# A change to a kernel

A Trainium2 kernel in raw Bass. Each change is traced through the code before it is run; then its result is given, and at the end why.

## The inputs

From the reference program:

~~~python
kernel_name = 'mk_xattn_seq_d4_seqx_r8_132c3b'
~~~

The reference program's inputs, by name, type and shape:

~~~text
x: float32 [16, 56, 256]
ctx_1024: float32 [16, 1500, 128]
pos_1xS: int32 [1, 56]
mask_BxS_ik0: int32 [16, 56]
mask_BxS2_bk0: bool [16, 1500]
L0_xattn_ln_in_w: float32 [256]
L0_xattn_ln_post_attn_w: float32 [256]
L0_xattn_ln_post_cross_w: float32 [256]
L0_xattn_v_qkv: float32 [256, 768]
L0_xattn_l_qkv: float32 [256, 768]
L0_xattn_v_dense: float32 [256, 256]
L0_xattn_l_dense: float32 [256, 256]
L0_xattn_cq_w: float32 [256, 128]
L0_xattn_ckv_w: float32 [128, 256]
L0_xattn_cdense_w: float32 [128, 256]
L0_xattn_v_gate: float32 [256, 688]
L0_xattn_v_up: float32 [256, 688]
L0_xattn_v_down: float32 [688, 256]
L0_xattn_l_gate: float32 [256, 688]
L0_xattn_l_up: float32 [256, 688]
L0_xattn_l_down: float32 [688, 256]
L1_xattn_W_mem: float32 [256, 128]
L1_xattn_W_gate: float32 [256, 512]
L1_xattn_b_gate: float32 [256]
L1_xattn_norm_w: float32 [256]
L2_xattn_ln_q_g: float32 [256]
L2_xattn_ln_q_b: float32 [256]
L2_xattn_Wq: float32 [256, 1024]
L2_xattn_Wkv: float32 [128, 2048]
L2_xattn_Wo: float32 [1024, 256]
L2_xattn_attn_gate: float32 [1]
L2_xattn_ln_ff_g: float32 [256]
L2_xattn_ln_ff_b: float32 [256]
L2_xattn_W1: float32 [256, 1024]
L2_xattn_W2: float32 [1024, 256]
L2_xattn_ff_gate: float32 [1]
L3_xattn_ln_q_g: float32 [256]
L3_xattn_ln_q_b: float32 [256]
L3_xattn_Wq: float32 [256, 1024]
L3_xattn_Wkv: float32 [128, 2048]
L3_xattn_Wo: float32 [1024, 256]
L3_xattn_attn_gate: float32 [1]
L3_xattn_ln_ff_g: float32 [256]
L3_xattn_ln_ff_b: float32 [256]
L3_xattn_W1: float32 [256, 1024]
L3_xattn_W2: float32 [1024, 256]
L3_xattn_ff_gate: float32 [1]
~~~

## The kernel

This version passes the check below. Parts that the changes do not touch are left out, as marked.

~~~python
from contextlib import ExitStack
import numpy as np
import concourse.bass as bass
from concourse import mybir
F32 = mybir.dt.float32
BF16 = mybir.dt.bfloat16
F16 = mybir.dt.float16
I32 = mybir.dt.int32
U8 = mybir.dt.uint8
ALU = mybir.AluOpType
ACT = mybir.ActivationFunctionType
AX_X = mybir.AxisListType.X
P = 128
B, S, D = 16, 56, 256
T = B * S
HT = T // 2
HB = B // 2
KD = D // P
# ... lines 19 to 23 left out
TK = CK // KT
HEADS = 16
# ... lines 26 to 35 left out
QG = 4
GR = P // QG
GC = HEADS // QG * S
# ... lines 39 to 42 left out
SHIFT = UP * UP
STACKED = 16 * 3 * QG
QP = 64
# ... lines 46 to 52 left out
def constants():
    ident = np.eye(P, dtype=np.float32)
    mean = np.full((P, P), 1.0 / D, np.float32)
# ... lines 56 to 146 left out
def half(h):
    return slice(h * HT, (h + 1) * HT)
def build(nc, a, out):
    ctx = ExitStack()
    with ctx:
# ... lines 152 to 155 left out
        def sem(name):
            if name not in sems:
                sems[name] = ctx.enter_context(nc.semaphore(name))
            return sems[name]
# ... lines 160 to 163 left out
        bank = [psum[:, i, :] for i in range(8)]
        const = sb("const", [P, nconst])
        K = {n: const[:, s:e] for n, (s, e) in where.items()}
        ident, mean = K["ident"], K["mean"]
        vec = sb("vec", [P, len(VECTORS), KD])
        gates = sb("gates", [P, 4])
        eps6, eps5 = sb("eps6", [P, 1]), sb("eps5", [P, 1])
        X = sb("X", [P, KD, T])
        XN = sb("XN", [P, KD, T])
        XA = sb("XA", [P, KD, T])
        XB = sb("XB", [P, KD, T])
        std = sb("std", [P, T])
# ... lines 176 to 180 left out
        R = sb("R", [P, B * HEADS * S])
# ... lines 182 to 223 left out
        z_sum = [XN[:, k, :] for k in range(2)]
        z_qh = pe_q[0][:, 0:T // 2].bitcast(F16)
        z_ql = pe_q[0][:, T // 2:T].bitcast(F16)
        z_dh, z_dl = (t[:, :, :].rearrange("p k t -> p (k t)").bitcast(F16)
                      .rearrange("p (b h s) -> p b h s", b=B, h=4) for t in (XB, XN))
        cmax, nnew, ddec, alpha, rsum = (sb(n, [P, 4]) for n in ("cmax", "nnew", "ddec", "alpha", "rsum"))
# ... lines 230 to 234 left out
        y_diag_all = XN[:, 1, :].bitcast(BF16)
        y_diag = [y_diag_all[:, p * QH:(p + 1) * QH] for p in range(2)]
        y_wide = XN[:, 0, 0:QH]
# ... lines 238 to 258 left out
        z_raw = XA[:, 0, 0:2 * GC].rearrange("p (x h s) -> p x h s", x=2, h=4)
        z_half = XA[:, 0, 2 * GC:3 * GC].rearrange("p (x h s) -> p x h s", x=2, h=2)
        z_few = XA[:, 0, 3 * GC:3 * GC + 2 * S].rearrange("p (x s) -> p x s", x=2)
# ... lines 262 to 282 left out
        QS = R[:, 0:7168].bitcast(F16).rearrange("p (g b n) -> p g b n", b=B, g=QG)
        KS = R[:, 7168:7168 + 4 * NK].bitcast(F16).rearrange("p (s g k) -> p s g k", s=2, g=QG)
# ... lines 285 to 288 left out
        def vector(name, k, l=None):
            return vec[:, VECTORS.index(name), k:k + 1]
# ... lines 291 to 293 left out
        def wait_alone(eng, name, value):
            eng.wait_ge(sem(name), value)
            eng.sem_inc(sem("waits_alone"), 1)
# ... lines 297 to 301 left out
        def emptied(eng, tag):
            n, bk, engine, count, old = ev.at[tag]
            eng.wait_ge(sem("emptied_" + engine), count)
        def take(eng, tag):
            n, bk, engine, count, old = ev.at[tag]
            eng.wait_ge(sem("acc_ready"), n + 1)
            return bank[bk]
# ... lines 309 to 347 left out
            if b == 0 and t < 2:
                at = (2 * t + 2, 2 * t + 3)
            else:
                at = (4 + t,)
            return [(b + 1 + k // UNITS, k % UNITS) for k in at if b + 1 + k // UNITS < B]
# ... lines 353 to 358 stand in the diff
        SUMS = NT - 3
        ADDED = NT - SUMS
        KR = 3 * GR + QG
        HALF = HEADS * S // 2
        PARTS = 2 * KT
# ... lines 364 to 392 left out
        def _(sp):
            def load(dst, src, name):
                sp.dma_start(dst, src).then_inc(sem(name), 16)
            load(ints[:, :], a["token_types"], "masks_in")
            load(posi[0:S, :], a["positions"], "masks_in")
            load(masku[0:B, :].bitcast(I32), a["mask"], "masks_in")
            load(masktu[0:TK, :].bitcast(I32), a["maskT"], "masks_in")
            load(const[:, :], a["const"], "const_in")
            load(vec[:, :, :], a["vectors"], "const_in")
            load(gates[:, :], a["gates"], "const_in")
            load(X[:, :, :], a["xT"].rearrange("(k p) t -> p k t", p=P), "x_in")
            load(w_qkv[:, 0], a["v_qkv"].rearrange("(k p) m -> p k m", p=P), "qkv_in")
            load(w_qkv[:, 1], a["l_qkv"].rearrange("(k p) m -> p k m", p=P), "qkv_in")
            load(w_dense[:, 0], a["v_dense"].rearrange("(k p) m -> p k m", p=P), "att_in")
            load(w_dense[:, 1], a["l_dense"].rearrange("(k p) m -> p k m", p=P), "att_in")
            load(w_cq, a["cq"].rearrange("(k p) m -> p k m", p=P), "att_in")
            load(w_ck, a["ck"], "att_in")
            load(w_cv, a["cv"], "att_in")
            load(w_cd, a["cdense"], "att_in")
            for x, n in enumerate(("v_gate", "l_gate", "v_up", "l_up")):
                load(w_gu[:, x], a[n].rearrange("(k p) m -> p k m", p=P), "mlp_in")
            full = (MT - 1) * P
            for x, n in enumerate(("v_down", "l_down")):
                load(w_down[:, x, 0:MT - 1], a[n][0:full, :].rearrange("(k p) m -> p k m", p=P), "mlp_in")
                load(w_down[0:MR, x, MT - 1], a[n][full:MLP, :], "mlp_in")
            def chunk(b, c, slot, name):
                load(ctxT[slot][:, :], a["ctxT"][:, bass.ds(b * NK + c * CK, CK)], name)
                load(ctxN[slot][0:TK, :, :].rearrange("p t c -> p (t c)"),
                     a["ctx"][bass.ds((b * CHUNKS + c) * TK, TK), :], name)
            def z_context(b):
                load(z_ctx[b % 2], a["ctxT"][:, b * NK:(b + 1) * NK], f"z_ctx{b % 2}")
            def stack_keys(b):
                sp.wait_ge(sem("z_kl"), PIECES * (b + 1))
                for g in range(QG):
                    for j, src in enumerate((z_kh[b % 2], z_kh[b % 2], z_kl[b % 2])):
                        load(KS[j * GR:(j + 1) * GR, b % 2, g, :], src[g * GR:(g + 1) * GR, :], f"z_stack{b % 2}")
            z_context(0)
            z_context(1)
            sp.wait_ge(sem("sa_out"), HB + 1)
            sp.wait_ge(sem("table_parts"), 1)
            load(bias_rows[:, :], biasb[0:B, :], "bias_kept")
            load(KS[3 * GR:KR].rearrange("p s g k -> p (s g k)"), a["shift"], "z_shift_rows")
# ... lines 435 to 444 stand in the diff
                    z_context(b + 2)
                if b + 1 < B:
                    if b > 0:
                        sp.wait_ge(sem("z_scores"), NT * b)
                    stack_keys(b + 1)
            emptied(sp, ("cdense", 1, 1))
            load(m_w, a["m_w"].rearrange("(k p) m -> p k m", p=P), "m_in")
            load(m_wT, a["m_wT"], "m_in")
            load(m_gate, a["m_gate"].rearrange("(k p) m -> p k m", p=P), "m_in")
            def attention_weights(l):
                load(x_wq, a["x_wq"][bass.ds(l, 1)].rearrange("o (k p) m -> p (o k) m", p=P), "xatt_in")
                src = a["x_wkT"][bass.ds(l, 1)].rearrange("o (m j d) c -> j d (o m) c", j=2, d=HDX)
                for j in range(2):
                    load(x_wkT[HDX * j:HDX * (j + 1)], src[j], "xatt_in")
                load(x_wv, a["x_wv"][bass.ds(l, 1)].rearrange("o p m -> p (o m)"), "xatt_in")
                load(x_wo, a["x_wo"][bass.ds(l, 1)].rearrange("o (k p) m -> p (o k) m", p=P), "xatt_in")
            attention_weights(0)
            def two_contexts(b, p):
                for j in range(2):
                    load(m_ctxT[p][j], a["ctxT"][:, bass.ds((2 * b + j) * NK, NK)], f"m_ctx{p}")
# ... lines 465 to 475 left out
            for l in range(2):
                def first_chunk(b, s, mask):
                    c = entry(sp, T_LIST + b, CHUNKS - 1)
                    chunk(b, c, s, f"x2_in{s}")
                    if mask:
                        load(y_mask[0:PR, s, 0:CK], bias_rows[b:b + 1, bass.ds(c * CK, CK)].to_broadcast([PR, CK]),
# ... lines 482 to 487 left out
                if l == 0:
                    sp.wait_ge(sem("block_done"), 1)
                else:
                    emptied(sp, ("ff2", 0, 1, 1))
                load(x_w1, a["x_w1"][bass.ds(l, 1)].rearrange("o (k p) m -> p (o k) m", p=P), "xff_in")
                load(x_w2, a["x_w2"][bass.ds(l, 1)].rearrange("o (k p) m -> p (o k) m", p=P), "xff_in")
# ... lines 494 to 509 left out
            for h in range(2):
                emptied(sp, ("ff2", 1, h, KD - 1))
                sp.dma_start(dst[:, :, half(h)], X[:, :, half(h)]).then_inc(sem("out_done"), 16)
            sp.wait_ge(sem("out_done"), 32)
        @block.gpsimd
        def _(pool):
            nc.gpsimd.memset(small[:, :], 0.0)
            nc.gpsimd.memset(eps6[:, :], 1e-6)
# ... lines 518 to 529 left out
            def stage_tokens(i, p):
                pool.wait_ge(sem("sa_vT"), i + 1)
                for bb in range(2):
                    t0 = i * PR + bb * S
                    for m in range(2):
                        last = nc.gpsimd.tensor_tensor(
# ... lines 536 to 538 left out
                last.then_inc(sem("sa_staged"), 1)
# ... lines 540 to 586 left out
                if b > 0:
                    pool.wait_ge(sem("z_done"), b)
                nc.gpsimd.tensor_tensor(z_few, z_half[:, :, 0, :], z_half[:, :, 1, :], ALU.add)\
                    .then_inc(sem("z_one_each"), 1)
            def quotient(b):
                pool.wait_ge(sem("z_inverted"), b + 1)
                nc.gpsimd.tensor_tensor(XA[:, 1, b * S:(b + 1) * S], z_few[:, 0, :], z_few[:, 1, :], ALU.mult)\
                    .then_inc(sem("z_done"), 1)
            for b in range(B):
                if b > 0:
                    divide(b - 1)
                if b > 1:
                    pool.wait_ge(sem("z_added"), ADDED * (b - 1))
                for t in range(1, SUMS + 1):
                    pool.wait_ge(sem("z_probs"), NT * b + t + 1 + 2)
                    if t > 1:
                        pool.wait_ge(sem("z_sums"), SUMS * b + t - 1)
                    first = z_p[0] if t == 1 else z_sum[b % 2]
                    nc.gpsimd.tensor_tensor(z_sum[b % 2][0:TK, :], first[0:TK, :], z_p[t % 4][0:TK, :], ALU.add)\
                        .then_inc(sem("z_sums"), 1)
# ... lines 607 to 664 left out
        def _(act):
            for x, c in CFG.items():
                act.sem_inc(sem(x + "_expd"), 2)
                act.sem_inc(sem(x + "_pT"), 2)
                act.sem_inc(sem(x + "_rows"), 2 * c["rounds"])
            act.sem_inc(sem("x2_expd"), 3)
            act.sem_inc(sem("x2_out"), 2)
            act.sem_inc(sem("sa_out"), 1)
            act.sem_inc(sem("m_rows"), 1)
            act.wait_ge(sem("const_in"), 48)
            nc.scalar.activation(gates[:, :], gates[:, :], ACT.Tanh).then_inc(sem("gates_ready"), 1)
# ... lines 676 to 681 left out
            def roots(tag, eps):
                for h in range(2):
                    act.wait_ge(sem(tag + "_var"), h + 1)
                    nc.scalar.activation(std[:, half(h)], bank[6 + h][:, 0:HT], ACT.Sqrt,
                                         bias=eps[:, :]).then_inc(sem(tag + "_std"), 1)
            def square(tag, l, h):
                act.wait_ge(sem(tag + "_centred"), 2 * l + h + 1)
                nc.scalar.activation(XB[:, :, half(h)], XN[:, :, half(h)], ACT.Square).then_inc(sem(tag + "_sq"), 1)
            def root(tag, l, h):
                act.wait_ge(sem(tag + "_var"), 2 * l + h + 1)
                nc.scalar.activation(std[:, half(h)], bank[5 + 2 * h][:, 0:HT], ACT.Sqrt, bias=eps5[:, :])\
# ... lines 693 to 696 left out
            def high_query(h, head, l):
                src = take(act, ("qk", l, h, head))
                nc.scalar.activation(y_q[:, HB * h:HB * (h + 1), 0, head * S:(head + 1) * S],
                                     src[:, 0:HT].rearrange("p (b s) -> p b s", b=HB), ACT.Copy, scale=UP)\
                    .then_inc(sem("q_high"), 1)
            squares("n1", lambda e, h: e.wait_ge(sem("x_in"), 16), X)
            roots("n1", eps6)
            act.sem_inc(sem("sa_pT"), 1)
            def sa_stage(i, p):
# ... lines 706 to 708 left out
                for d in range(2):
                    last = nc.scalar.activation(s_v[p][:, :, :, d, 0:S].rearrange("p b m s -> p m b s"), tokens(4),
                                                ACT.Copy)
                last.then_inc(sem("sa_staged_qv"), 1)
            def sa_exps(i, p):
                act.wait_ge(sem("sa_shifted"), i + 1)
                nc.scalar.activation(s_p[p], s_p[p], ACT.Exp, scale=float(HD0) ** -0.5).then_inc(sem("sa_exp"), 1)
            def sa_turned(i, p):
                act.wait_ge(sem("sa_turned"), i + 1 + 2)
                act.wait_ge(sem("sa_ctx"), i + 1)
                for j in range(2):
                    last = nc.scalar.activation(s_pT[p][:, 4 * j:4 * j + 4, :],
                                                bank[3 + j][:, :].rearrange("p (r q) -> p r q", r=4), ACT.Copy)
                last.then_inc(sem("sa_pT"), 1)
            def sa_attended(i):
                act.wait_ge(sem("sa_ctx"), i + 1 + 2)
                dst = XN[:, :, bass.ds(i * PR, PR)].rearrange("p m (b q) -> p m b q", b=2)
                nc.scalar.activation(dst, bank[5][:, 0:4 * S].rearrange("p (b m q) -> p m b q", b=2, m=2), ACT.Copy)\
                    .then_inc(sem("sa_out"), 1)
            def sa_turn(i, p, first=False, last=False, behind=True):
                if behind:
                    sa_stage(i + 2, p)
                if not last:
# ... lines 732 to 747 left out
            sa_turn(HB - 1, 1, last=True, behind=False)
            sa_attended(HB - 1)
            squares("n2", lambda e, h: emptied(e, ("dense0", h, 1)), X)
            roots("n2", eps6)
            act.sem_inc(sem("z_probs"), 2)
            def shifts(b):
                act.wait_ge(sem("z_turned"), b + 1)
                turned = bank[7][3 * GR:KR, 0:GC].rearrange("p (g n) -> p g n", g=1).to_broadcast([QG, QG, GC])
                nc.scalar.activation(QS[3 * GR:KR, :, b, :], turned, ACT.Copy, scale=1.0 / SHIFT)\
                    .then_inc(sem("z_shifts"), 1)
            def high_keys(b, c, bk=7):
                act.wait_ge(sem("z_k"), PIECES * b + c + 1)
                if b > 1 and c == 0:
                    act.wait_ge(sem(f"z_stack{b % 2}"), STACKED * (b // 2))
                    act.wait_ge(sem("z_unit"), UNITS * (b - 1))
                nc.scalar.activation(z_kh[b % 2][:, c * PC:(c + 1) * PC], bank[bk][:, 0:PC], ACT.Copy, scale=UP)\
                    .then_inc(sem("z_kh"), 1)
            def values(b, c, bk=7):
# ... lines 766 to 768 left out
                nc.scalar.activation(z_v[b % 2][0:TK, 4 * c:4 * c + 4, :],
                                     bank[bk][0:TK, :].rearrange("p (t c) -> p t c", t=4), ACT.Copy)\
                    .then_inc(sem("z_values"), 1)
            def exps(b, t):
# ... lines 773 to 776 left out
                    act.wait_ge(sem("z_sums"), SUMS * b + max(t - 4, 1))
                elif b > 0 and t < SUMS - 7:
                    act.wait_ge(sem("z_pv"), g - 3)
                    act.wait_ge(sem("z_sums"), SUMS * (b - 1) + 8 + t)
# ... lines 781 to 783 left out
                nc.scalar.activation(z_p[t % 4][0:TK, :].rearrange("p (k n) -> p k n", k=2), psum[0:TK, s:s + 2, 0:2 * GC],
                                     ACT.Exp, scale=float(CHD0) ** -0.5 / (UP * UP)).then_inc(sem("z_probs"), 1)
            def evacuate(b):
# ... lines 787 to 789 left out
                nc.scalar.activation(z_raw.rearrange("p x h s -> p (x h s)"), bank[6][:, 0:2 * GC], ACT.Copy)\
# ... lines 791 to 793 left out
            for h in range(2):
                emptied(act, ("cq", h))
            for h in range(4):
                last = nc.scalar.activation(z_dh[:, :, h, :], XA[:, 0, :].rearrange("p (b s) -> p b s", b=B), ACT.Copy,
                                            scale=K["quad"][:, h:h + 1])
# ... lines 799 to 804 stand in the diff
            exps(0, 0)
            for b in range(B):
                for t in range(NT):
                    if t == 0 and b > 0:
                        evacuate(b - 1)
# ... lines 810 to 822 left out
            def attention(x, l, total):
# ... lines 824 to 826 left out
                def exps(e0, u):
# ... lines 828 to 832 left out
                    nc.scalar.activation(alpha[0:M, q:q + 1], ddec[0:M, q:q + 1], ACT.Exp)
                    nc.scalar.activation(probs[u % 2][0:M, :], bank[u % 2][0:M, 0:CK], ACT.Exp,
# ... lines 835 to 885 left out
            squares("n3", lambda e, h: emptied(e, ("cdense", h, 1)), X)
            roots("n3", eps6)
            for h in range(2):
                for m in range(MT):
                    emptied(act, ("gate", h, m))
                    g = XN[0:P if m < MT - 1 else MR, m % 2, half(h)]
                    nc.scalar.activation(g, g, ACT.Silu).then_inc(sem("silu"), 1)
            for h in range(2):
                copy(("q1", h), XA[:, 0, half(h)], scale=float(D) ** -0.5)
# ... lines 895 to 898 left out
            for h in range(2):
                for m in range(KD):
                    copy(("mgate", h, m), XN[:, m, half(h)], func=ACT.Sigmoid, bias=vector("L1_xattn_b_gate", m))
            squares("n4", lambda e, h: e.wait_ge(sem("fused"), h + 1), XN)
            roots("n4", eps6)
# ... lines 904 to 916 left out
            square("nq", 0, 0)
            root("nq", 0, 0)
            for l in range(2):
                queries(l, 0, {0: lambda: square("nq", l, 1), 2: lambda: root("nq", l, 1)})
                queries(l, 1, {})
                def exps(u, b, c):
                    t, g = u // 2, u % 2
                    nc.scalar.activation(y_pT[t][0:TK, g * HALF:(g + 1) * HALF], bank[2 + u % 3][0:TK, 0:HALF], ACT.Exp,
                                         bias=y_bias[0:TK, bass.ds(b * NT + c * KT + t, 1)], scale=1.0 / SHIFT)\
                        .then_inc(sem("x2_expd"), 1)
                following = [None]
                def step(b, s, nxt, nxt2, nxt3, several):
# ... lines 929 to 937 left out
                    def extra(x, i):
                        c = entry(act, T_LIST + i * B + b, CHUNKS - 1)
                        extra_step(act, x, 22)
                        nc.scalar.activation(y_alpha[0:PR, :], y_step[0:PR, :], ACT.Exp, scale=1.0 / SHIFT)\
                            .then_inc(sem("x2_extra"), 1)
                        for u in range(PARTS):
                            extra_step(act, x, 29 + 3 * u)
                            t, g = u // 2, u % 2
                            nc.scalar.activation(y_pT[t][0:TK, g * HALF:(g + 1) * HALF], bank[2 + u % 3][0:TK, 0:HALF],
                                                 ACT.Exp, bias=y_bias[0:TK, bass.ds(b * NT + c * KT + t, 1)],
                                                 scale=1.0 / SHIFT).then_inc(sem("x2_extra"), 1)
# ... lines 949 to 960 left out
                hidden(l, 1, {2: lambda: square("nq", 1, 0), 3: lambda: root("nq", 1, 0)} if l == 0 else {})
        @block.vector
        def _(dve):
            for x in CFG:
                dve.sem_inc(sem(x + "_added"), 4)
            dve.sem_inc(sem("x2_rowmax"), 2)
            dve.sem_inc(sem("x2_den"), 1)
            dve.sem_inc(sem("x2_dsum"), 2)
            V = nc.vector
            step = [0, 0]
            def then(ins):
                step[1] += 1
                ins.then_inc(sem("dve_step"), 1)
                dve.wait_ge(sem("dve_step"), step[0] + step[1])
# ... lines 975 to 980 left out
            then(V.tensor_scalar(is1, ints, 1.0, None, ALU.is_equal))
            is1v, vmv = is1.rearrange("p (b s) -> p b s", b=B), vm[:, :].rearrange("p (b s) -> p b s", b=B)
            V.tensor_tensor(vmv[:, :, 0:S - 1], is1v[:, :, 0:S - 1], is1v[:, :, 1:S], ALU.mult)
            then(V.memset(vmv[:, :, S - 1:S], 0.0))
            def weigh(tag, w):
                for h in range(2):
                    for k in range(KD):
                        last = V.tensor_scalar(XN[:, k, half(h)], X[:, k, half(h)], vector(w, k), None, ALU.mult)
                    last.then_inc(sem(tag + "_ready"), 1)
            def inverse_roots(tag):
                for h in range(2):
                    dve.wait_ge(sem(tag + "_std"), h + 1)
                    then(V.reciprocal(std[:, half(h)], std[:, half(h)]))
            def normalise(tag, src, dst, w):
                for h in range(2):
                    dve.wait_ge(sem(tag + "_std"), h + 1)
                    then(V.reciprocal(std[:, half(h)], std[:, half(h)]))
                    for k in range(KD):
                        last = V.scalar_tensor_tensor(dst[:, k, half(h)], src[:, k, half(h)], vector(w, k),
                                                      std[:, half(h)], ALU.mult, ALU.mult)
                    last.then_inc(sem(tag + "_ready"), 1)
            def by_expert(tag, h):
                for k in range(KD):
                    last = V.tensor_tensor(XA[:, k, half(h)], XN[:, k, half(h)], vm[:, half(h)], ALU.mult)
                then(last)
                for k in range(KD):
                    last = V.tensor_tensor(XB[:, k, half(h)], XN[:, k, half(h)], XA[:, k, half(h)], ALU.subtract)
                last.then_inc(sem(tag), 1)
            def add_to_x(tag, m, h, gate=None):
                src = take(dve, tag)
                if gate is None:
                    inc_empty(V.tensor_tensor(X[:, m, half(h)], X[:, m, half(h)], src[:, 0:HT], ALU.add))
                else:
                    inc_empty(V.scalar_tensor_tensor(X[:, m, half(h)], src[:, 0:HT], gate, X[:, m, half(h)],
# ... lines 1015 to 1021 left out
            def leave(h, m):
                src = take(dve, ("qkv", h, m))
                inc_empty(V.tensor_tensor(qkv[:, m, half(h)], src[:, 0:HT], std[:, half(h)], ALU.mult))
# ... lines 1025 to 1027 left out
            then(V.tensor_scalar(posf[0:S, :], posi[0:S, :], float(S - 1), 0.0, ALU.min, ALU.max))
# ... lines 1029 to 1032 left out
            then(V.tensor_copy(maskf[0:B, :], masku[0:B, :]))
# ... lines 1034 to 1045 left out
            for j in range(CHUNKS):
                is_j, numbered = small[0:B, 20:24], small[0:B, 24:28]
                then(V.tensor_scalar(is_j, place, float(j), None, ALU.is_equal))
                then(V.tensor_tensor(is_j, is_j, go, ALU.mult))
                for c in range(CHUNKS):
                    last = V.tensor_scalar(numbered[:, c:c + 1], is_j[:, c:c + 1], float(c), None, ALU.mult)
                then(last)
                then(V.tensor_reduce(small[0:B, 16 + j:17 + j], numbered, AX_X, ALU.add))
            then(V.tensor_scalar(maskf[0:B, :], maskf[0:B, :], -1.0, BIG, ALU.add, ALU.mult))
            V.tensor_scalar(biasb[0:B, :], maskf[0:B, :], any1, None, ALU.mult)
            then(V.tensor_scalar(small[:, 30:31], small[:, 4:5], D * float(HDX) ** -0.5, None, ALU.mult))
# ... lines 1057 to 1059 left out
            for m in range(3 * KD):
                leave(1, m)
                if m == SETUP_AT:
# ... lines 1063 to 1068 left out
                    then(V.tensor_copy(masktf[0:TK, :], masktu[0:TK, :]))
                    then(V.tensor_scalar(masktf[0:TK, :], masktf[0:TK, :], -1.0, BIG / 0.125, ALU.add, ALU.mult))
                    then(V.tensor_tensor(y_bias[0:TK, :].rearrange("p (b t) -> p b t", b=B),
# ... lines 1072 to 1076 left out
            for h in range(2):
                for m in range(2 * KD):
                    src = take(dve, ("turn", h, m))
                    V.tensor_tensor(by_seq(XN[:, m % 2, half(h)]), by_seq(src[:, 0:HT]), bs(sinT), ALU.mult)
                    then(V.tensor_tensor(by_seq(qkv[:, m, half(h)]), by_seq(qkv[:, m, half(h)]), bs(cosT), ALU.mult))
                    inc_empty(V.tensor_tensor(qkv[:, m, half(h)], qkv[:, m, half(h)], XN[:, m % 2, half(h)], ALU.add))
            dve.sem_inc(sem("sa_masked"), 1)
            dve.sem_inc(sem("sa_vbd"), 1)
# ... lines 1085 to 1087 left out
            def sa_shift(i, p, count):
                dve.wait_ge(sem("sa_scores"), i + 1)
                dve.wait_ge(sem("sa_turned"), i + 1)
                for m in range(2):
                    last = V.tensor_tensor(s_p[p][:, 8 * m:8 * m + 8, :],
# ... lines 1093 to 1095 left out
                last.then_inc(sem("sa_masked"), 1)
# ... lines 1097 to 1102 left out
                for j in range(2):
                    src = bank[2][QP * j:QP * j + QP, :].rearrange("p (b r i d) -> p b r i d", b=2, r=PAIRS, i=2)
                    last = V.tensor_copy(s_vbd[p][QP * j:QP * j + QP, :, :, HD0 * j:HD0 * j + HD0], src[:, :, :, j, :])
                last.then_inc(sem("sa_vbd"), 1)
            def sa_divide(i, p, count):
# ... lines 1108 to 1110 left out
                V.reciprocal(s_inv, s_sum).then_inc(sem("dve_step"), 1)
# ... lines 1112 to 1132 left out
            for h in range(2):
                src = take(dve, ("cq", h))
                inc_empty(V.scalar_tensor_tensor(XA[:, 0, half(h)], src[:, 0:HT], UP, std[:, half(h)],
                                                 ALU.mult, ALU.mult))
            def low_keys(b, c, bk=7):
                dve.wait_ge(sem("z_kh"), PIECES * b + c + 1)
                if b > 1 and c == 0:
                    dve.wait_ge(sem(f"z_stack{b % 2}"), STACKED * (b // 2))
                at = slice(c * PC, (c + 1) * PC)
                V.scalar_tensor_tensor(z_kl[b % 2][:, at], bank[bk][:, 0:PC], UP, z_kh[b % 2][:, at],
                                       ALU.mult, ALU.subtract).then_inc(sem("z_kl"), 1)
            def maximum(b, k, lo=4):
                c, i = k // QG, k % QG
# ... lines 1146 to 1156 left out
            def invert(b):
                dve.wait_ge(sem("z_one_each"), b + 1)
                V.reciprocal(z_few[:, 1, :], z_few[:, 1, :]).then_inc(sem("z_inverted"), 1)
            for h in range(2):
                emptied(dve, ("cq", h))
            then(V.tensor_copy(z_qh, XA[:, 0, :]))
            then(V.tensor_tensor(z_ql, XA[:, 0, :], z_qh, ALU.subtract))
            for h in range(4):
                last = V.tensor_scalar(z_dl[:, :, h, :], z_ql.rearrange("p (b s) -> p b s", b=B),
                                       K["quad"][:, h:h + 1], None, ALU.mult)
            last.then_inc(sem("z_low"), 1)
# ... lines 1168 to 1190 left out
            def attention(x, l, total):
# ... lines 1192 to 1194 left out
                def maximum(p, e0, u):
                    g, q, j = e0 * n + u, u % 4, u % n
                    dve.wait_ge(sem(x + "_scores"), g + 2)
                    V.tensor_reduce(cmax[0:M, q:q + 1], bank[u % 2][0:M, 0:CK], AX_X, ALU.max, negate=True)\
# ... lines 1199 to 1201 left out
                    V.tensor_tensor(nnew[0:M, q:q + 1], cmax[0:M, q:q + 1], old, ALU.min)
                    V.scalar_tensor_tensor(ddec[0:M, q:q + 1], cmax[0:M, q:q + 1], old, old,
# ... lines 1204 to 1235 left out
                def attend(b, p, before, behind):
# ... lines 1237 to 1239 left out
                    V.reciprocal(rl[p][0:M, 0:n], lsum[p][0:M, 0:n]).then_inc(sem(x + "_inverse"), 1)
# ... lines 1241 to 1250 left out
            then(V.tensor_tensor(std_v, std[:, :], vm[:, :], ALU.mult))
            then(V.tensor_tensor(std_l, std[:, :], std_v, ALU.subtract))
            for h in range(2):
                for m in range(MT):
                    r = P if m < MT - 1 else MR
                    g = XN[0:r, m % 2, half(h)]
                    src = take(dve, ("gate", h, m))
                    inc_empty(V.tensor_tensor(g, src[0:r, 0:HT], std[0:r, half(h)], ALU.mult))
                    src = take(dve, ("up", h, m))
                    dve.wait_ge(sem("silu"), MT * h + m + 1)
                    then(V.tensor_tensor(g, g, src[0:r, 0:HT], ALU.mult))
# ... lines 1262 to 1266 left out
            attention("x1", 0, None)
            for h in range(2):
                for m in range(KD):
                    emptied(dve, ("mgate", h, m))
                    then(V.tensor_tensor(XN[:, m, half(h)], XN[:, m, half(h)], XA[:, m, half(h)], ALU.mult))
# ... lines 1272 to 1281 stand in the diff
                dve.wait_ge(sem(tag + "_mean"), 2 * l + h + 1)
                for k in range(KD):
                    last = V.tensor_tensor(XN[:, k, half(h)], X[:, k, half(h)], bank[4 + 2 * h][:, 0:HT], ALU.subtract)
                last.then_inc(sem(tag + "_centred"), 1)
            def inverse_root(tag, l, h, part):
                dve.wait_ge(sem(tag + "_std"), 2 * l + h + 1)
                at = slice(h * HT + part * HT // 2, h * HT + (part + 1) * HT // 2)
                then(V.reciprocal(std[:, at], std[:, at]))
            def scale(tag, l, h, g, b):
                for k in range(KD):
                    last = V.tensor_tensor(XN[:, k, half(h)], XN[:, k, half(h)], std[:, half(h)], ALU.mult)
                then(last)
                for k in range(KD):
                    last = V.tensor_scalar(XN[:, k, half(h)], XN[:, k, half(h)], xvec(g, k, l), xvec(b, k, l),
                                           ALU.mult, ALU.add)
                last.then_inc(sem(tag + "_ready"), 1)
            def norm(tag, l, h, g, b):
                centre(tag, l, h)
                for part in range(2):
                    inverse_root(tag, l, h, part)
                scale(tag, l, h, g, b)
            def queries(l, h, between):
                for m in range(XT + 1):
                    if m < XT:
                        src = take(dve, ("q", l, h, m))
                        some = (anys[:, HB * h:HB * (h + 1)].rearrange("p (b o) -> p b o", o=1).to_broadcast([P, HB, S]))
                        inc_empty(V.tensor_tensor(by_seq(XA[:, m % 2, half(h)]), by_seq(src[:, 0:HT]), some, ALU.mult))
# ... lines 1309 to 1317 left out
            def projected(l, h, between):
# ... lines 1319 to 1325 left out
                for m in range(KD):
                    dve.wait_ge(sem("wo_ready"), 4 * l + 2 * h + m + 1)
                    V.scalar_tensor_tensor(X[:, m, half(h)], bank[4 + 2 * h + m][:, 0:HT], gates[:, 2 * l:2 * l + 1],
                                           X[:, m, half(h)], ALU.mult, ALU.add).then_inc(sem("attended"), 1)
                dve.wait_ge(sem("attended"), 4 * l + 2 * h + 2)
            def fed_forward(l, h):
# ... lines 1332 to 1338 stand in the diff
                queries(l, 1, {})
                def maximum(b, p, j):
                    wait_at(dve, "x2_scores", PAIRS * (l * B + b) + j + 1)
                    V.tensor_reduce(y_max[p][0:PR, j:j + 1], bank[j % 2][0:PR, 0:CK], AX_X, ALU.max)\
                        .then_inc(sem("x2_rowmax"), 1)
# ... lines 1344 to 1355 left out
                def invert(k, g):
                    part = y_den[:, bass.ds(k, 1), g * HALF // 2:(g + 1) * HALF // 2].rearrange("p b n -> p (b n)")
                    V.reciprocal(part, part).then_inc(sem("x2_inverted"), 1)
# ... lines 1359 to 1367 left out
                def batch(b, s, nxt, nxt2, nxt3, several):
# ... lines 1369 to 1381 left out
                    def extra(x, i):
# ... lines 1383 to 1395 left out
                        for g in range(2):
                            half_g = slice(g * HALF, (g + 1) * HALF)
                            V.tensor_copy(y_wide[:, half_g], bank[2 + g][:, 0:HALF])
                            last = V.tensor_tensor(y_sum[0:TK, half_g], y_sum[0:TK, half_g], bank[2 + g][0:TK, 0:HALF],
                                                   ALU.mult)
                        last.then_inc(sem("x2_extra"), 1)
                        extra_step(dve, x, 27)
                        for g in range(2):
                            half_g = slice(g * HALF, (g + 1) * HALF)
                            last = V.tensor_tensor(y_sofar[:, half_g], bank[5 + g][:, 0:HALF], y_wide[:, half_g], ALU.mult)
                        last.then_inc(sem("x2_extra"), 1)
# ... lines 1407 to 1423 left out
                projected(l, 1, {1: lambda: centre("nf", l, 0), 4: lambda: inverse_root("nf", l, 0, 0),
                                 5: lambda: inverse_root("nf", l, 0, 1), 6: lambda: scale("nf", l, 0, 2, 3)})
                norm("nf", l, 1, 2, 3)
                fed_forward(l, 0)
                if l == 0:
                    norm("nq", 1, 0, 0, 1)
                fed_forward(l, 1)
        @block.tensor
        def _(pe):
            pe.sem_inc(sem("x2_pv"), PARTS)
            pe.sem_inc(sem("x2_extra"), 1)
            for x, c in CFG.items():
                pe.sem_inc(sem(x + "_scores"), 1)
                pe.sem_inc(sem(x + "_turned"), 2)
                pe.sem_inc(sem(x + "_pv"), 2)
                pe.sem_inc(sem(x + "_oT"), 2 * c["rounds"])
            for name in ("sa_vT", "sa_turned", "sa_ctx"):
                pe.sem_inc(sem(name), 2)
            def product(tag, parts):
                n, bk, engine, count, old = ev.at[tag]
                if old is not None:
                    emptied(pe, old)
                for i, (w, m) in enumerate(parts):
                    mm = pe.matmul(bank[bk][0:w.shape[-1], 0:HT], w, m, start=(i == 0), stop=(i == len(parts) - 1))
# ... lines 1448 to 1450 left out
            def average(tag, what, src, ready, sq=None):
                for h in range(2):
                    ready(h)
                    for k in range(KD):
                        mm = pe.matmul(bank[6 + h][:, 0:HT], mean, sq[h][:, k] if sq else src[:, k, half(h)], start=(k == 0),
                                       stop=(k == KD - 1))
                    mm.then_inc(sem(tag + what), 1)
            def variance(tag):
                average(tag, "_var", XB, lambda h: pe.wait_ge(sem(tag + "_sq"), h + 1),
                        sq0 if tag in ("n1", "n2", "n3") else None)
            def half_mean(tag, h):
                for k in range(KD):
                    mm = pe.matmul(bank[4 + 2 * h][:, 0:HT], mean, X[:, k, half(h)], start=(k == 0), stop=(k == KD - 1))
                mm.then_inc(sem(tag + "_mean"), 1)
            def half_variance(tag, l, h):
                pe.wait_ge(sem(tag + "_sq"), 2 * l + h + 1)
                for k in range(KD):
                    mm = pe.matmul(bank[5 + 2 * h][:, 0:HT], mean, XB[:, k, half(h)], start=(k == 0), stop=(k == KD - 1))
                mm.then_inc(sem(tag + "_var"), 1)
            pe.wait_ge(sem("const_in"), 48)
            variance("n1")
            pe.wait_ge(sem("qkv_in"), 32)
            for h in range(2):
                pe.wait_ge(sem("experts1"), h + 1)
                for m in range(3 * KD):
                    product(("qkv", h, m), [(features(w_qkv[:, x, k], m), src[:, k, half(h)])
                                            for x, src in enumerate((XA, XB)) for k in range(KD)])
# ... lines 1478 to 1483 left out
                    pe.matmul(bank[4][:, PR:PR + B], mean, R[:, 13880:13880 + B], start=True, stop=True)
# ... lines 1485 to 1544 left out
            for h in range(2):
                pe.wait_ge(sem("experts2"), h + 1)
                for m in range(KD):
                    product(("dense0", h, m), [(features(w_dense[:, x, k], m), src[:, k, half(h)])
                                               for x, src in enumerate((XA, XB)) for k in range(KD)])
            variance("n2")
            for h in range(2):
                pe.wait_ge(sem("n2_ready"), h + 1)
                product(("cq", h), [(w_cq[:, k], XN[:, k, half(h)]) for k in range(KD)])
            def keys(b, c, side, bk=7):
# ... lines 1555 to 1562 left out
                at = slice(side * (PC // 2), (side + 1) * (PC // 2))
                mm = pe.matmul(bank[bk][:, at], w_ck, z_ctx[b % 2][:, c * PC:(c + 1) * PC][:, at], start=True, stop=True)
                if side == 1:
                    mm.then_inc(sem("z_k"), 1)
            def values(b, c, side, bk=7):
# ... lines 1568 to 1573 left out
                for j in range(2 * side, 2 * side + 2):
                    t = 4 * c + j
                    mm = pe.matmul(bank[bk][0:TK, j * C:(j + 1) * C], z_ctx[b % 2][:, t * TK:(t + 1) * TK], w_cv,
# ... lines 1577 to 1579 left out
            def unit(b, k, lo=4):
                c, i = k // QG, k % QG
# ... lines 1582 to 1587 left out
                for j in range(2):
                    g = 2 * (i // 2) + j
                    at = slice(g * GR, (g + 1) * GR)
                    mm = pe.matmul(bank[lo + j][0:PR, 0:PC],
                                   z_dh[at, b, 2 * (i % 2):2 * (i % 2) + 2, :].rearrange("p h s -> p (h s)"),
                                   z_kh[b % 2][at, c * PC:(c + 1) * PC], start=True, stop=True)
                mm.then_inc(sem("z_unit"), 1)
            def turn_maxima(b):
# ... lines 1596 to 1600 left out
                for e in range(2):
                    mm = pe.matmul(bank[7][3 * GR:KR, e * PR:(e + 1) * PR], z_max[0:PR, e:PAIRS:2], ident[0:PR, 0:PR],
                                   start=True, stop=True)
                mm.then_inc(sem("z_turned"), 1)
            def scores(b, t):
                if t == 0:
                    pe.wait_ge(sem("z_shifts"), b + 1)
                    pe.wait_ge(sem(f"z_stack{b % 2}"), STACKED * (b // 2 + 1))
                pe.wait_ge(sem("z_probs"), NT * b + t + 1)
                for g in range(QG):
                    mm = pe.matmul(bank[2 * (t % 2) + g // 2][0:TK, g % 2 * GC:(g % 2 + 1) * GC],
                                   KS[0:KR, b % 2, g, t * TK:(t + 1) * TK], QS[0:KR, g, b, :], start=True, stop=True)
                mm.then_inc(sem("z_scores"), 1)
            def sums(b, i):
                if i == ADDED - 1:
                    pe.wait_ge(sem("z_sums"), SUMS * (b + 1))
                part = z_p[(SUMS + 1 + i) % 4] if i < ADDED - 1 else z_sum[b % 2]
                for g in range(QG):
                    mm = pe.matmul(bank[6][g * GR:(g + 1) * GR, GC:2 * GC], z_ones[0:TK, :],
                                   part[0:TK, g * GC:(g + 1) * GC], start=(i == 0), stop=(i == ADDED - 1))
                mm.then_inc(sem("z_added"), 1)
            def attended(b, t):
# ... lines 1623 to 1626 left out
                pe.wait_ge(sem("z_probs"), NT * b + t + 1 + 2)
                for g in range(QG):
                    q, cols = slice(g * GR, (g + 1) * GR), slice(g * GC, (g + 1) * GC)
                    mm = pe.matmul(bank[6][q, 0:GC], z_v[b % 2][0:TK, t, q], z_p[t % 4][0:TK, cols],
                                   start=(t == 0), stop=(t == NT - 1))
# ... lines 1632 to 1638 stand in the diff
            for c in range(PIECES):
                for side in range(2):
                    keys(0, c, side, FIRST_KEYS[c])
            pe.wait_ge(sem("n2_std"), 2)
            for c in range(PIECES):
# ... lines 1644 to 1647 left out
            warm(0, WARM)
            pe.wait_ge(sem("z_high"), 1)
            for k in range(UNITS):
# ... lines 1651 to 1656 left out
                if k in KEYS_BEHIND:
                    for side in range(2):
                        keys(1, KEYS_BEHIND[k], side)
                elif k > 1:
                    warm(6, 2)
# ... lines 1662 to 1671 stand in the diff
                        unit(m, k)
                    if b + 1 < B and t == TURN_AT:
                        turn_maxima(b + 1)
                    for turn in range(2):
                        if b + 1 < B and t in VALUES_AT and VALUES_AT[t][1] != turn:
                            values(b + 1, *VALUES_AT[t])
                        if b + 2 < B and t in KEYS_AT and KEYS_AT[t][1] != turn:
                            keys(b + 2, *KEYS_AT[t])
# ... lines 1680 to 1694 stand in the diff
                n, M, rounds, per, N = c["pairs"], c["rows"], c["rounds"], c["per"], c["walks"]
                U = n if c["masked"] else CHUNKS * n
                def scores(b, p, e0, i, u, cid, landed):
                    g, j = e0 * n + u, u % n
                    if u == 0:
# ... lines 1700 to 1720 left out
                def attended(p, e0, u):
# ... lines 1722 to 1726 left out
                    for t in range(KT):
                        if not c["masked"]:
                            for j in range(2):
                                q = slice(QP * j, QP * (j + 1))
# ... lines 1731 to 1800 left out
            variance("n3")
            pe.wait_ge(sem("mlp_in"), 128)
            for h in range(2):
                pe.wait_ge(sem("experts3"), h + 1)
                for m in range(MT):
                    r = P if m < MT - 1 else MR
                    for g, name in enumerate(("gate", "up")):
                        product((name, h, m), [(features(w_gu[:, 2 * g + x, k], m, r), src[:, k, half(h)])
                                               for x, src in enumerate((XA, XB)) for k in range(KD)])
            for h in range(2):
                emptied(pe, ("up", h, MT - 1))
                for m in range(KD):
                    product(("down", h, m), [
                        (w_down[0:(P if k < MT - 1 else MR), x, k, m * P:(m + 1) * P],
                         src[0:(P if k < MT - 1 else MR), k, half(h)])
                        for x, src in enumerate((hv, hl)) for k in range(MT)])
            pe.wait_ge(sem("m_in"), 48)
            for h in range(2):
                emptied(pe, ("down", h, 1))
                product(("q1", h), [(m_w[:, k], X[:, k, half(h)]) for k in range(KD)])
            emptied(pe, ("q1", 1))
            attention("x1", 0, None, None, None)
            for h in range(2):
                for m in range(KD):
                    product(("mc", h, m), [(features(m_wT, m), XB[:, 0, half(h)])])
            for h in range(2):
                emptied(pe, ("mc", h, 1))
# ... lines 1828 to 1836 stand in the diff
                if l == 0:
                    pe.wait_ge(sem("n4_ready"), h + 1)
                else:
                    emptied(pe, ("ff2", 0, h, KD - 1))
                half_mean("nq", h)
            def queries(l, h, between):
                pe.wait_ge(sem("nq_ready"), 2 * l + h + 1)
                for m in range(XT + 1):
                    if m < XT:
                        product(("q", l, h, m), [(features(x_wq[:, k], m), XN[:, k, half(h)]) for k in range(KD)])
                    if m >= 1:
                        emptied(pe, ("q", l, h, m - 1))
                        for j in range(2):
                            rows_j = slice(HDX * j, HDX * (j + 1))
# ... lines 1851 to 1854 left out
            def projected(l, h, between):
                for m in range(XT + 1):
                    if m < XT:
                        n, bk, engine, count, old = ev.at[("av", l, h, m)]
                        emptied(pe, old)
                        for j in range(2):
                            mm = pe.matmul(bank[bk][HDX * j:HDX * (j + 1), 0:HT],
# ... lines 1862 to 1877 left out
            def hidden(l, h, between):
                pe.wait_ge(sem("nf_ready"), 2 * l + h + 1)
                for m in range(FF // P):
                    product(("ff1", l, h, m), [(features(x_w1[:, k], m), XN[:, k, half(h)]) for k in range(KD)])
                    if m in between:
                        between[m]()
                emptied(pe, ("ff1", l, h, FF // P - 1))
# ... lines 1885 to 1891 stand in the diff
                queries(l, 1, {})
                def scores_of(b, s, c, j):
                    if c is None:
                        return pe.matmul(bank[j % 2][0:PR, 0:CK], y_q[:, b, 0, j * PR:(j + 1) * PR], y_k[:, s, 0, 0:CK],
                                         start=True, stop=True)
# ... lines 1897 to 1906 left out
                def turned_scores(b, s, u):
                    t, g = u // 2, u % 2
                    dst, at = bank[2 + u % 3][0:TK, 0:HALF], slice(t * TK, (t + 1) * TK)
# ... lines 1910 to 1996 left out
                if l == 0:
                    hidden(l, 1, {1: lambda: query_mean(1, 0), 4: lambda: half_variance("nq", 1, 0)})
                else:
                    hidden(l, 1, {})
def arrange(x, ctx_1024, pos_1xS, mask_BxS_ik0, mask_BxS2_bk0, **w):
# ... lines 2002 to 2005 left out
    arrays = {
# ... lines 2007 to 2010 left out
        "const": constants()[0],
        "vectors": c(np.stack([i[n].reshape(KD, P) for n in VECTORS]).transpose(2, 0, 1)),
        "shift": np.broadcast_to(SHIFT * np.eye(QG, dtype=np.float16)[:, None, :, None], (QG, 2, QG, NK)).reshape(QG, -1),
# ... lines 2014 to 2040 left out
~~~

## The check

Each version is built for the chip and then run in the instruction-level simulator with its race detector on. The run must end, and the outputs must be finite and agree with the reference within bounds. A version can fail by a data race, a semaphore race, a deadlock, NaN or inf, wrong values, a read of memory that it has not written, or a refusal by the build. The simulator fills memory that was never written with NaN and refuses most reads of bytes that still belong to an earlier tile.

## Change 1, to the kernel above

~~~diff
--- before.py
+++ after.py
@@ -353,6 +353,8 @@
         FIRST_KEYS, FIRST_VALUES, FIRST_UNITS = (4, 5, 2), (3, 6, 7), (0, 4, 2)
         KEYS_BEHIND = {3: 0, 6: 1, 9: 2}
         WARM = 12
+        COOL = 3
+        EARLY = 4
         VALUES_AT = {0: (0, 0), 1: (0, 1), 2: (1, 0), 3: (1, 1), 4: (2, 0), 5: (2, 1)}
         KEYS_AT = {6: (0, 0), 7: (0, 1), 9: (1, 0), 10: (1, 1), 11: (2, 0), 12: (2, 1)}
         TURN_AT = 8
@@ -435,10 +437,11 @@
             stack_keys(0)
             sp.wait_ge(sem("z_high"), 1)
             sp.wait_ge(sem("z_low"), 1)
-            for g in range(QG):
-                for j, src in enumerate((z_dh, z_dl, z_dh)):
-                    load(QS[j * GR:(j + 1) * GR, g, :, :],
-                         src[g * GR:(g + 1) * GR].rearrange("p b h s -> p b (h s)"), "z_queries")
+            for part, some in enumerate((slice(0, EARLY), slice(EARLY, B))):
+                for g in range(QG):
+                    for j, src in enumerate((z_dh, z_dl, z_dh)):
+                        load(QS[j * GR:(j + 1) * GR, g, some, :],
+                             src[g * GR:(g + 1) * GR, some].rearrange("p b h s -> p b (h s)"), f"z_queries{part}")
             for b in range(B):
                 if b + 2 < B:
                     sp.wait_ge(sem("z_v"), PIECES * (b + 1))
@@ -799,6 +802,7 @@
             last.then_inc(sem("z_high"), 1)
             for c in range(PIECES):
                 values(0, c, FIRST_VALUES[c])
+            nc.scalar.activation(cmax[:, 0:1], eps6[:, :], ACT.Exp)
             for c in range(PIECES):
                 high_keys(1, c)
             shifts(0)
@@ -1272,10 +1276,6 @@
                     last = V.tensor_tensor(XN[:, m, half(h)], XN[:, m, half(h)], X[:, m, half(h)], ALU.add)
                 last.then_inc(sem("fused"), 1)
             dve.wait_ge(sem("fused"), 2)
-            normalise("n4", XN, X, "L1_xattn_norm_w")
-            dve.wait_ge(sem("n4_ready"), 2)
-            dve.wait_ge(sem("gates_ready"), 1)
-            dve.sem_inc(sem("block_done"), 1)
             more = entry(dve, T_MORE, MORE)
             V.memset(y_sum, 1.0).then_inc(sem("x2_first_sum"), 1)
             def centre(tag, l, h):
@@ -1332,7 +1332,25 @@
                 for m in range(KD):
                     add_to_x(("ff2", l, h, m), m, h, gates[:, 2 * l + 1:2 * l + 2])
                 emptied(dve, ("ff2", l, h, KD - 1))
-            norm("nq", 0, 0, 0, 1)
+            def normalised(h):
+                then(V.reciprocal(std[:, half(h)], std[:, half(h)]))
+            def fused_scale(h):
+                for k in range(KD):
+                    last = V.scalar_tensor_tensor(X[:, k, half(h)], XN[:, k, half(h)], vector("L1_xattn_norm_w", k),
+                                                  std[:, half(h)], ALU.mult, ALU.mult)
+                last.then_inc(sem("n4_ready"), 1)
+            for h in range(2):
+                dve.wait_ge(sem("n4_std"), h + 1)
+                normalised(h)
+                if h == 1:
+                    centre("nq", 0, 0)
+                fused_scale(h)
+            dve.wait_ge(sem("n4_ready"), 2)
+            dve.wait_ge(sem("gates_ready"), 1)
+            dve.sem_inc(sem("block_done"), 1)
+            for part in range(2):
+                inverse_root("nq", 0, 0, part)
+            scale("nq", 0, 0, 0, 1)
             for l in range(2):
                 queries(l, 0, {0: lambda: centre("nq", l, 1), 3: lambda: inverse_root("nq", l, 1, 0),
                                4: lambda: inverse_root("nq", l, 1, 1), 5: lambda: scale("nq", l, 1, 0, 1)})
@@ -1632,7 +1650,7 @@
                 mm.then_inc(sem("z_pv"), 1)
             def warm(bk, n):
                 for _ in range(n):
-                    pe.matmul(bank[bk][:, 0:GC], mean, X[:, 0, 0:GC], start=True, stop=True)
+                    pe.matmul(bank[bk][:, 0:GC], mean, const[:, 0:GC], start=True, stop=True)
             pe.wait_ge(sem("z_clear"), 1)
             for m in range(KD):
                 emptied(pe, ("dense0", 1, m))
@@ -1662,10 +1680,11 @@
             turn_maxima(0)
             unit(1, 0)
             warm(6, 4)
-            pe.wait_ge(sem("z_queries"), STACKED)
+            pe.wait_ge(sem("z_queries0"), STACKED)
             pe.wait_ge(sem("z_shift_rows"), 16)
             scores(0, 0)
             unit(1, 1)
+            warm(6, 4)
             for b in range(B):
                 for t in range(NT):
                     for m, k in ahead(b, t)[0:1]:
@@ -1680,15 +1699,20 @@
                         if turn == 0 and t + 1 < NT:
                             scores(b, t + 1)
                         elif turn == 0 and b + 1 < B:
+                            if b + 1 == EARLY:
+                                pe.wait_ge(sem("z_queries1"), STACKED)
                             scores(b + 1, 0)
                     attended(b, t)
                     for m, k in ahead(b, t)[1:2]:
                         unit(m, k)
+                    if b == B - 1 and t >= COOL:
+                        warm(7, 1)
                 sums(b, 0)
                 if b + 2 < B:
                     keys(b + 2, *KEYS_AT[NT])
                 for i in range(1, ADDED):
                     sums(b, i)
+            warm(7, 10)
             pe.wait_ge(sem("z_done"), B)
             def attention(x, l, total, even, odd):
                 c = CFG[x]
@@ -1828,9 +1852,10 @@
                 for m in range(KD):
                     product(("mgate", h, m), [(features(m_gate[:, k], m), X[:, k, half(h)]) for k in range(KD)]
                             + [(features(m_gate[:, KD + k], m), XA[:, k, half(h)]) for k in range(KD)])
-            variance("n4")
             pe.wait_ge(sem("table_ready"), 1)
             more = entry(pe, T_MORE, MORE)
+            variance("n4")
+            warm(4, 10)
             pe.wait_ge(sem("ones_ready"), 1)
             pe.wait_ge(sem("x2_first_sum"), 1)
             def query_mean(l, h):
@@ -1885,7 +1910,9 @@
                 for m in range(KD):
                     product(("ff2", l, h, m), [(features(x_w2[:, k], m), hid[:, k, half(h)]) for k in range(FF // P)])
             query_mean(0, 0)
+            warm(5, 3)
             half_variance("nq", 0, 0)
+            warm(7, 10)
             for l in range(2):
                 pe.wait_ge(sem("xatt_in"), 80 * l + 80)
                 queries(l, 0, {0: lambda: query_mean(l, 1), 2: lambda: half_variance("nq", l, 1)})
~~~

### Trace

1. Hunks in order.
 - Constants `COOL = 3` and `EARLY = 4`.
 - SP: the 12 query loads into `QS` become two parts, batches 0..3 on `z_queries0` and 4..15 on `z_queries1`. Sources are `z_dh` (XB) and `z_dl` (XN).
 - ACT: an `Exp` from `eps6` into `cmax[:, 0:1]`.
 - DVE: `normalise("n4", ...)` and `block_done` move behind the `y_sum` memset. They are interleaved with `centre("nq", 0, 0)`.
 - `warm` streams `const[:, 0:GC]` instead of X.
 - PE waits for `z_queries0`, with `z_queries1` before `scores(4, 0)`. New warms go to bank 6, bank 7 (b = 15) and bank 7 after the loop.
 - PE: `variance("n4")` goes behind the table entry, then `warm(4, 10)`, `warm(5, 3)` and `warm(7, 10)`.

2. Query semaphore counts. Each part has 4 groups × 3 sources = 12 DMAs, 12 × 16 = 192, and `STACKED = 16 * 3 * QG` = 192. Both waits ask for the full sum of their own semaphore, so no partial count passes. The `z_queries1` wait runs once, at b = 3, before `scores(4, 0)`, and SP issues part 1 without waiting on PE. No deadlock. Shapes: destination [32, 4 or 12, 224], source the same after `(h s)`. The counts are sound.

3. Does anything else depend on all the loads being finished? The old single wait also told PE, and all that follows it, that the reads of the sources had ended. `z_dl` is XN viewed as fp16: 2 × 896 fp32 = 3584 fp16 per partition, 224 fp16 = 112 fp32 columns per batch. So XN[:, 0, :] holds batches 0..7 and XN[:, 1, :] holds 8..15. `z_sum = [XN[:, k, :] for k in range(2)]` lies on the same bytes.

4. The first writer of `z_sum[0]` is Pool, at b = 0, t = 1: `nc.gpsimd.tensor_tensor(z_sum[b % 2][0:TK, :], first..., z_p[t % 4]..., ALU.add)`. Its printed wait is `z_probs >= NT*0 + 1 + 1 + 2` = 4. ACT seeds 2, `exps(0, 0)` makes 3 and `exps(0, 1)` makes 4. At b = 0 the `z_added` wait is skipped (`b > 1`), and so is the `divide` (`b > 0`).

5. What `z_probs` = 4 implies: `scores(0, 0)` and `scores(0, 1)` have run. `scores(0, 0)` stands behind `z_queries0 >= 192`. `z_queries1` is awaited only at b = 3, a full three batches later. In the old code the chain Pool ← ACT ← PE ← all 12 full loads covered every read of `z_dl`. In the new one it covers batches 0..3 only.

6. Does the SP queue close it? Part 1 is issued after part 0, so completion of part 0 says nothing about part 1, even on an ordered queue. The Trainium skill's page on DMA bandwidth and descriptors says completion is not FIFO per issuing engine, and that only the full semaphore increment shows the transfer is over. No printed wait orders Pool behind part 1.

7. Bytes in conflict: part 1, j = 1, reads `z_dl` rows g*32..g*32+31 for batches 4..15. Batches 4..7 are fp32 columns 448..895 of XN[:, 0, :]. Pool writes columns 0..895 of that row on partitions 0..TK-1, `QG * GC` = 4 × 224 = 896 columns. They overlap from group 0 on. At b = 1, `z_sum[1]` covers batches 8..15. Overwriting would also put fp32 sums into the low query parts. The pages left out of Pool (540 to 586) could contain a wait, but the name `z_queries1` is new and the diff adds it only in SP and PE; a left-out wait cannot use it. This one stays open: an unordered read and write.

8. Other source: `z_dh` in XB. `unit` reads it up to batch 15, and no printed early writer of XB appears in this phase. It does not conflict.

9. `scores` reading `QS`: `QS[0:KR, g, b, :]` for b < 4 touches only part 0, plus the shift rows, which ACT writes at partitions 96..99. Part 1 writes partitions 0..95, batches 4 on, before their wait. Disjoint.

10. ACT `Exp` into `cmax[:, 0:1]`: `eps6` has been used by the earlier `roots` as bias, so it is written. The next user is DVE in `attention("x1")`, behind many later ACT increments. Shape [P, 1] to [P, 1] is legal.

11. `const[:, 0:GC]` is 224 columns; `ident` and `mean` alone give 256, and `const_in` is awaited at 48. Moving X out of the operand removes a read.

12. New bank 7 warms at b = 15, t ≥ 3: the last `turn_maxima(15)` result is read by `shifts(15)`, and `scores(15, 0)` waits `z_shifts >= 16`. The values for 15 were produced at b = 14; ACT's place for that evacuation is left out, as is the head of `attended`. `warm(6, 4)` after `unit(1, 1)` precedes `attended(0, 0)`, whose `start` resets the sums; the earlier `warm(6, 4)` uses that bank already. Nothing new is visible.

13. DVE reorder: h = 0 gives `n4_ready` 1. PE `query_mean(0, 0)` waits for 1 and raises `nq_mean`, which `centre` awaits before `fused_scale(1)`. No cycle. `centre` writes XN half 0 after `fused_scale(0)` has completed, shown by `nq_mean` through `n4_ready`. `fused_scale(1)` uses half 1 of XN and std. ACT `root("nq", 0, 0)` writes std half 0 only after centring. Clean.

14. `warm(7, 10)` after `half_variance("nq", 0, 0)`: bank 7 holds n4's second variance, read by ACT for `n4_std` 2. The `nq_sq` wait follows DVE's `n4_std >= 2` through `nq_centred`, so the read is over. `warm(5, 3)` and `warm(4, 10)` sit after `n4_sq`, which follows `fused` and the emptied gate banks. The location of `y_sum`, now set before `block_done`, is left out.

15. Weighing: steps 13 and 14 hold on the printed lines. The fault of steps 3 to 7 is missing order on every schedule: part 1's DMA reads of `z_dl` against Pool's first `z_sum[0]` write, early in batch 0. A detector of unordered accesses should report it before any value is compared. Wrong values are second, if the DMA happens to be late. The forecast is a data race on XN.

Verdict before the run: it fails with a data race (chance of passing: 9 in 100).

### Result

The version failed with a data race.

~~~text
RaceCondition: Single-core race (core 0)
WRITE(XN) without proper synchronization with prior op READ(XN) that updates z_queries1 to 32, but this WRITE only waited on z_queries1 >= 0. The prior op is SDMA packets on HWDGE queue of SP (qSPDynamicHW) engines 0,1,2,3,4,5,6,7,8,9,10,11,12,13,14,15 (#53 on engine 0).
Prior Instruction I-110 :  SP DMACopy out=[dt.float16@R_set+918400:[[28672, 32], [1, 2688]]] in=[dt.float16@XN_set+896:[[3584, 32], [1, 2688]]] queue=qSPDynamicHW mode=Copy oob_is_err=True cce_op=AluOpType.bypass single_packet=False ant_dge_precooked=False  update:S[z_queries1]+=16
Current Instruction I-3284 :  PL TensorTensor wait:S[z_probs]>=4 out=[dt.float32@XN_set:[[1792, 125], [1, 896]]] in=[dt.float32@WBZ_set+8576:[[12416, 125], [1, 896]], dt.float32@WBZ_set+9472:[[12416, 125], [1, 896]]] op=AluOpType.add  update:S[z_sums]++1
~~~

## Trying a fix

Steps 3 to 7 found it. The prior DMA, which takes `z_queries1` to 32, is part 1 with g = 0, j = 1: it reads `z_dl` from XN+896 (4 × 224 fp16), 2688 elements for 12 batches. Pool's `z_sum[0]` write, behind `z_probs>=4`, lacks a wait for `z_queries1`; 192 supplies it.

~~~diff
--- before.py
+++ after.py
@@ -601,4 +601,6 @@
                 if b > 1:
                     pool.wait_ge(sem("z_added"), ADDED * (b - 1))
+                if b == 0:
+                    pool.wait_ge(sem("z_queries1"), STACKED)
                 for t in range(1, SUMS + 1):
                     pool.wait_ge(sem("z_probs"), NT * b + t + 1 + 2)
~~~

Pool's first write of either `z_sum` now follows all 12 reads of part 1, and its queue order carries that to b = 1; part 0 is already covered through `z_probs`. SP issues part 1 without waiting for Pool, so no cycle arises, and PE keeps its early start on `z_queries0`. The remaining risk is a second fault hidden by the stop, likely in the moved `y_sum` memset or the bank 7 warms, whose neighbours are left out. Chance of passing: 85 in 100.

The patched version passed the check.

The run confirms that the wait for 192 removes the reported race and that no second fault shows in the simulator; the patched version was not run on a chip. The patch cures the fault and keeps the split. It gives up part of the overlap: Pool's first sum, and exponentials that wait for `z_sums`, now stand behind all of part 1, its `z_dh` loads included. A separate semaphore for the `z_dl` loads would narrow that. The unchanged hunks were not tested alone.

## Why change 1 failed

The deciding rule: a compute engine's write over a DMA's source bytes has to be ordered behind the DMA's completion, directly or through other engines; the Trainium skill's page on DMA adds that on a DMA's own semaphore only the full increment, not a partial count, shows that it has finished. Before the change the single `z_queries` wait of 192 covered all reads of XN and reached Pool through PE and ACT. On a chip nothing orders the two either, so a late load would copy sums into the low query parts; not run.

The trace in hindsight. The forecast before the run of change 1 was right. Steps 3 to 7 decided it and hold. Step 7 ruled out a wait on `z_queries1` in the unprinted Pool lines, and the message bears that out with `z_queries1 >= 0`. Steps 10, 12 and 14 rest partly on left-out lines (later users of `cmax`, evacuation of bank 7, readers of the gate banks, place of `y_sum`). The patched version keeps those edits, and the check raises no complaint about them.

To carry over. When one DMA semaphore is split so that a consumer can start early, list every later writer of the loads' source bytes and every user of their destinations, aliases included. Check that each is still ordered, by its own wait or through another engine's, behind the full count of the part that touches those bytes.
